# A change to a kernel

A Trainium2 kernel in raw Bass. Each change is traced through the code before it is run; then its result is given, and at the end why.

## The inputs

From the reference program:

~~~python
kernel_name = 'mk_prb_d1_jaxref_r2_24aaca'
_drawn_inputs = setup_inputs
def setup_inputs(seed: int=0):
    np.random.seed(seed)
    _w = jnp.asarray
    def _L0_attn_setup():
        import jax, jax.numpy as jnp
        import numpy as np
        EMB = 512
        HEADS = 16
        HEAD_DIM = EMB // HEADS
        key = jax.random.key(seed)
        ks = jax.random.split(key, 5)
        B, N = (2, 1024)
        x = jax.random.normal(ks[0], (B, N, EMB), dtype=jnp.float32)
        lim_qkv = 1.0 / np.sqrt(EMB)
        qkv_w = jax.random.uniform(ks[1], (3 * EMB, EMB), minval=-lim_qkv, maxval=lim_qkv, dtype=jnp.float32)
        qkv_b = jax.random.uniform(ks[2], (3 * EMB,), minval=-lim_qkv, maxval=lim_qkv, dtype=jnp.float32)
        proj_w = jax.random.uniform(ks[3], (EMB, EMB), minval=-lim_qkv, maxval=lim_qkv, dtype=jnp.float32)
        proj_b = jax.random.uniform(ks[4], (EMB,), minval=-lim_qkv, maxval=lim_qkv, dtype=jnp.float32)
        return {'x': x, 'qkv_w': qkv_w, 'qkv_b': qkv_b, 'proj_w': proj_w, 'proj_b': proj_b}
    _L0_attn_in = _L0_attn_setup()
    def _L0_ffn_setup():
        import jax, jax.numpy as jnp
        import numpy as np
        TOP_K = 2
        key = jax.random.key(seed)
        ks = jax.random.split(key, 6)
        B, S, D, E = (8, 2048, 512, 8)
        s = 1.0 / np.sqrt(D)
        return {'x': jax.random.normal(ks[0], (B, S, D), dtype=jnp.float32), 'Wr': jax.random.normal(ks[1], (D, E), dtype=jnp.float32) * s, 'br': jnp.zeros((E,), dtype=jnp.float32), 'W1': jax.random.normal(ks[2], (E, D, D), dtype=jnp.float32) * s, 'b1': jnp.zeros((E, D), dtype=jnp.float32), 'W2': jax.random.normal(ks[3], (E, D, D), dtype=jnp.float32) * s, 'b2': jnp.zeros((E, D), dtype=jnp.float32)}
    _L0_ffn_in = _L0_ffn_setup()
    _d = {'L0_attn_x': _L0_attn_in['x'], 'L0_attn_qkv_w': _L0_attn_in['qkv_w'], 'L0_attn_qkv_b': _L0_attn_in['qkv_b'], 'L0_attn_proj_w': _L0_attn_in['proj_w'], 'L0_attn_proj_b': _L0_attn_in['proj_b'], 'L0_ffn_Wr': _L0_ffn_in['Wr'], 'L0_ffn_br': _L0_ffn_in['br'], 'L0_ffn_W1': _L0_ffn_in['W1'], 'L0_ffn_b1': _L0_ffn_in['b1'], 'L0_ffn_W2': _L0_ffn_in['W2'], 'L0_ffn_b2': _L0_ffn_in['b2']}
    _x0 = _d['L0_attn_x']
    _d['L0_attn_x'] = jax.random.normal(jax.random.fold_in(jax.random.key(seed), 1), (4, 2048, 512), dtype=_x0.dtype)
    del _x0
    return _d
def setup_inputs(seed=0):
    import zlib
    import numpy as np
    out = dict(_drawn_inputs(seed))
    spreads = {'L0_ffn_br': (0.0, 0.1), 'L0_ffn_b1': (0.0, 0.1), 'L0_ffn_b2': (0.0, 0.1)}
    factors = {'L0_attn_qkv_w': 3.531, 'L0_attn_qkv_b': 4.175, 'L0_attn_proj_b': 3.037}
    for name, (base, spread) in spreads.items():
        noise = np.random.default_rng([zlib.crc32(name.encode()), seed]).standard_normal(out[name].shape)
        drawn = base * np.exp(spread * noise) if base else spread * noise
        out[name] = jnp.asarray(drawn.astype(out[name].dtype))
    for name, factor in factors.items():
        out[name] = (out[name] * factor).astype(out[name].dtype)
    return out
~~~

## The kernel

This version passes the check below. Parts that the changes do not touch are left out, as marked.

~~~python
import concourse.bass as bass
from concourse import mybir
from collections import namedtuple
from contextlib import ExitStack
F32 = mybir.dt.float32
F32R = mybir.dt.float32r
U32 = mybir.dt.uint32
ALU = mybir.AluOpType
ACT = mybir.ActivationFunctionType
AX = mybir.AxisListType
P = 128
B, N, C = 4, 2048, 512
H, D = 16, 32
E = 8
EPS = 1e-5
SCALE = float(D) ** -0.5
CC = C // P
TOK = 512
NCH = N // TOK
TT = TOK // P
HQ = H // 4
NQ = B * HQ
KT = N // P
def since(base, count):
    return max(base + count, 0) if isinstance(base, int) else base + count
Front = namedtuple("Front", "at space ident ident_ok ones unit_max row_max shift head_ld q_ld unit_ready bank_read max_done rows_ready "
                            "shift_done shift_ld ones_ok")
def next_place(nc):
    return -(-nc.sbuf_base // 32) * 32
def front_keys(front):
    return front.space[0:3 * D + 1, 0:4 * N].rearrange("p (h n) -> p h n", n=N)
def front_queries(front, qc):
    at = 4 * N + qc * 4 * TOK
    return front.space[0:3 * D + 1, at:at + 4 * TOK].rearrange("p (h n) -> p h n", n=TOK)
def dense_stage(nc, front, x, x0, wqkvT, qk_bT, v_b, wr, br, w1, b1T, w2, b2, proj_b, qh_d, ql_d, kh_d, kl_d, v_d, y_d):
    NW = 3 * C
    WP = 2 * C
    ORDER = ["qk"] * 8 + ["v"] * 4 + ["h", "h", "t"] * 4
    PER = {k: ORDER.count(k) for k in ("qk", "v", "h", "t")}
    ctx = ExitStack()
    with ctx:
        def sb(name, shape, dt):
            return ctx.enter_context(nc.sbuf_tensor(name, shape, dt))
        def sem(name):
            return ctx.enter_context(nc.semaphore(name))
        wq_flat = [front.space[:, i * CC * NW:(i + 1) * CC * NW] for i in range(2)]
        wq_hi, wq_lo = (w.rearrange("p (c n) -> p c n", n=NW) for w in wq_flat)
# ... lines 48 to 54 stand in the diff
        h_hi = sb("h_hi", [P, 2, TOK], F32R)
        h_lo = sb("h_lo", [P, 2, TOK], F32R)
        qk_hi = sb("qk_hi", [P, 2, TOK], F32R)
        qk_lo = sb("qk_lo", [P, 2, TOK], F32R)
        v_out = sb("v_out", [P, 2, C], F32)
        y_out = sb("y_out", [P, 2, C], F32)
        x_res = sb("x_res", [P, 2, C], F32)
        v_bias = sb("v_bias", [P, C], F32)
        p_bias = sb("p_bias", [P, C], F32)
        y_bias = sb("y_bias", [P, C], F32)
        qk_bias = sb("qk_bias", [P, 8], F32)
        b1_sb = sb("b1_sb", [P, 2, CC], F32)
        ident, ident_ok = front.ident, front.ident_ok
# ... lines 68 to 77 left out
        br_sb = sb("br_sb", [B, E], F32)
        score = sb("score", [B, E], F32)
        top = sb("top", [B, E], F32)
        top_i = sb("top_i", [B, E], U32)
# ... lines 82 to 87 stand in the diff
        stage_ld = [sem(f"stage_ld{i}") for i in range(2)]
        flat_ld = [sem(f"flat_ld{i}") for i in range(3)]
        w_hi_done, w_lo_done = sem("w_hi_done"), sem("w_lo_done")
        x_ld = [sem(f"x_ld{i}") for i in range(TT)]
        ln_step, var_summed, var_ready, rstd_done, ln_done = sem("ln_step"), sem("var_summed"), sem("var_ready"), sem("rstd_done"), sem("ln_done")
        ready = {k: sem(f"{k}_ready") for k in ("qk", "v", "h", "t")}
        t_hi, t_lo = sem("t_hi"), sem("t_lo")
        qk_hi_done, qk_lo_done = sem("qk_hi_done"), sem("qk_lo_done")
        v_done, gelu_done, h_hi_done, h_lo_done, h_used = (
            sem(n) for n in ("v_done", "gelu_done", "h_hi_done", "h_lo_done", "h_used"))
        emptied = {"qk": qk_lo_done, "v": v_done, "h": gelu_done, "t": t_lo}
        o_ready, y_added, y_done = sem("o_ready"), sem("y_added"), sem("y_done")
        qk_st = [sem(f"qk_st{i}") for i in range(2)]
        v_st = [sem(f"v_st{i}") for i in range(2)]
        y_st = [sem(f"y_st{i}") for i in range(2)]
        res_ld = [sem(f"res_ld{i}") for i in range(2)]
        b1_ld, bias_half, bias_done = sem("b1_ld"), sem("bias_half"), sem("bias_done")
        NPRE = CC * NW // WP
        NEXP = 2 * 2 * CC * C // WP
# ... lines 107 to 129 left out
                return o_ready, b * NCH * TT + i * TT
            return h_used, since(b * NCH * 7, i * 7 + max(j - 1, 0))
        def bank_of_t(n):
            return n if n < TT else (8 + 4 + 3 * (n % TT) + 2) % 4
# ... lines 134 to 144 stand in the diff
                sp.dma_start(x0_sb, x0).then_inc(x0_ld, 16)
                for t in range(TT):
                    sp.dma_start(xt[:, t, :], x[t * P:(t + 1) * P, :]).then_inc(x_ld[t], 16)
                sp.dma_start(wr_sb[:, :, :], wr.rearrange("(c p) e -> p c e", p=P)).then_inc(const_ld, 16)
# ... lines 149 to 159 left out
                for t in range(TT):
                    sp.wait_ge(ready["t"], t + 1)
                    sp.dma_start(xt[:, t, :], x[TOK + t * P:TOK + (t + 1) * P, :]).then_inc(x_ld[t], 16)
# ... lines 163 to 165 left out
                def load_piece(b, pick, m):
                    e, mat, c2 = m // 4, m // 2 % 2, m % 2
                    sp.wait_ge(w_lo_done, b * NEXP + NPRE + m - 1)
                    src = (w1, w2)[mat][bass.ds(pick[e], 1), c2 * 2 * P:(c2 + 1) * 2 * P, :]
                    sp.dma_start(stage[:, m % 2, :].rearrange("p (c n) -> p c n", n=C),
# ... lines 171 to 176 stand in the diff
                        sp.wait_ge(qk_st[i], B * NCH * 4 * 32)
                    for qc in range(2):
# ... lines 179 to 185 stand in the diff
                def turn(b, last):
                    def load_first_bias(pick):
                        sp.wait_ge(gelu_done, b * NCH * PER["h"])
                        for e in range(2):
                            sp.dma_start(b1_sb[:, e, :], b1T[bass.ds(pick[e], 1), :, :].rearrange("a p c -> (a p) c")).then_inc(b1_ld, 16)
                    def load_second_bias(pick):
                        sp.wait_ge(y_added, b * NCH * TT)
                        for e in range(2):
# ... lines 194 to 199 stand in the diff
                            sp.wait_ge(qk_lo_done, b * NCH * 8 + i * 8 + m + 1)
                            sp.dma_start(hi_d[bass.ds(b * HQ + m % 4, 1), :, dst].rearrange("a p n -> (a p) n"),
                                         qk_hi[:, m % 2, :].bitcast(F32)).then_inc(qk_st[m % 2], 16)
                            sp.dma_start(lo_d[bass.ds(b * HQ + m % 4, 1), :, dst].rearrange("a p n -> (a p) n"),
                                         qk_lo[:, m % 2, :].bitcast(F32)).then_inc(qk_st[m % 2], 16)
# ... lines 205 to 211 left out
                        for t in range(TT):
                            sp.wait_ge(v_done, b * NCH * TT + i * TT + t + 1)
# ... lines 214 to 223 left out
                        if not (last and i >= NCH - 2):
                            for t in range(TT):
                                sp.wait_ge(ready["t"], b * NCH * TT + i * TT + TT + t + 1)
                                sp.dma_start(xt[:, t, :], x[bass.ds(tok + 2 * TOK + t * P, P), :]).then_inc(x_ld[t], 16)
# ... lines 228 to 236 left out
                        for t in range(TT):
                            if i == 0 and t < 2:
                                sp.wait_ge(bias_half, b + 1)
                            else:
                                sp.wait_ge(y_added, b * NCH * TT + i * TT + t - 1)
# ... lines 242 to 251 left out
                sp.dma_start(front_queries(front, 0)[3 * D:3 * D + 1, :, :].bitcast(F32), front.shift[:, :].bitcast(F32)).then_inc(front.shift_ld, 16)
                for i in range(2):
                    sp.wait_ge(qk_st[i], B * NCH * 4 * 32)
# ... lines 255 to 257 left out
            def _(pool):
                pool.memset(ident[:, :], 0.0).then_inc(zeroed, 1)
                pool.wait_ge(zeroed, 1)
                pool.affine_select(out=ident[:, :], in_=ident[:, :], compare_op=ALU.not_equal, fill=1.0, base=0,
                                   pattern=[[-1, P]], channel_multiplier=1).then_inc(ident_ok, 1)
                def inverse_deviation(rows, cols, count):
                    pool.wait_ge(var_ready, count)
                    pool.tensor_tensor(rstd[0:rows, 0:cols], var_eps[0:rows, 0:cols], minus_half[0:rows, 0:cols],
# ... lines 266 to 271 left out
                def turn(b, last):
                    for i in range(NCH):
                        if not (last and i == NCH - 1):
                            inverse_deviation(P, TT, b * NCH + i + 3)
                        for j in range(8):
# ... lines 277 to 281 left out
                            if last and i == NCH - 1 and 2 <= j < 6:
                                pool.wait_ge(ready["v"], B * NCH * TT)
                                pool.wait_ge(h_lo_done, b * NCH * 8 + n + 1)
                                pool.memset(front_keys(front)[3 * D:3 * D + 1, j - 2, :].bitcast(F32), 1.0).then_inc(front.ones_ok, 1)
                                pool.wait_ge(front.ones_ok, j)
                        for t in range(TT):
# ... lines 288 to 290 left out
                            pool.wait_ge(y_added, b * NCH * TT + n + 1)
# ... lines 292 to 295 left out
            def _(act):
                def transposed_hi(b, n, s, t):
                    act.wait_ge(ready["t"], b * NCH * TT + n + 1)
                    act.activation(xnT_hi[:, s, :, t * P:(t + 1) * P],
                                   rot[bank_of_t(n)][:, :].rearrange("p (c n) -> p c n", n=P), ACT.Copy).then_inc(t_hi, 1)
                def expert(b, m):
                    act.wait_ge(stage_ld[m % 2], 16 * (2 if m % 2 else 1) + 16 * (NEXP // 2 * b + m // 2 + 1))
                    if not is_first(b):
                        if m < 2:
                            act.wait_ge(ready["h"], b * NCH * 8 - 4)
                        elif m < 4:
                            act.wait_ge(h_used, b * NCH * 7 - 3)
                        elif m < 6:
                            act.wait_ge(ready["h"], b * NCH * 8)
# ... lines 310 to 313 left out
                for k in range(NPRE):
# ... lines 315 to 318 left out
                    act.activation(wq_hi[:, :, k * PW:(k + 1) * PW], pre_place[k], ACT.Copy).then_inc(w_hi_done, 1)
                def turn(b, last):
                    for i in range(NCH):
                        for m in range(8):
                            n = i * 8 + m
                            act.wait_ge(ready["qk"], b * NCH * 8 + n + 1)
                            if n == 0:
                                act.wait_ge(const_ld, 80)
                            act.wait_ge(qk_st[m % 2], since(b * NCH * 4 * 32, (n // 2) * 32))
                            act.activation(qk_hi[:, m % 2, :], rot[m % 4][:, :], ACT.Identity,
# ... lines 329 to 333 left out
                        for j in range(8):
# ... lines 335 to 337 left out
                            act.wait_ge(ready["h"], b * NCH * 8 + n + 1)
                            act.wait_ge(h_lo_done, since(b * NCH * 8, n - 1))
                            act.activation(h_f[:, j % 2, :], rot[bank_of_h(j, last and i == NCH - 1)][:, :], ACT.Gelu,
                                           bias=b1_sb[:, j // 4, j % 4:j % 4 + 1]).then_inc(gelu_done, 1)
# ... lines 342 to 351 left out
                act.wait_ge(front.rows_ready, 1)
                act.activation(front.shift[:, :], rot[0][0:4 * TT, 0:P], ACT.Copy, scale=-1.0).then_inc(front.shift_done, 1)
            @block.vector
            def _(dve):
                dve.wait_ge(x0_ld, 16)
                def combine(rows, cols, stepped, count):
                    r, c = slice(0, rows), slice(0, cols)
# ... lines 359 to 363 left out
                    dve.scalar_tensor_tensor(out=mean_gap[r, c], in0=mean_gap[r, c], scalar=C / 4.0, in1=mean_gap[r, c],
# ... lines 365 to 369 left out
                    dve.tensor_scalar(var_eps[r, c], var_eps[r, c], 1.0 / C, EPS, ALU.mult, ALU.add).then_inc(var_ready, 1)
# ... lines 371 to 384 left out
                def transposed_lo(b, n, s, t):
                    dve.wait_ge(t_hi, b * NCH * TT + n + 1)
                    dst = slice(t * P, (t + 1) * P)
                    dve.tensor_tensor(xnT_lo[:, s, :, dst], rot[bank_of_t(n)][:, :].rearrange("p (c n) -> p c n", n=P),
                                      xnT_hi[:, s, :, dst].bitcast(F32), ALU.subtract).then_inc(t_lo, 1)
# ... lines 390 to 396 stand in the diff
                                             scalar=0.5 if m // 2 % 2 else 1.0,
                                             in1=we_flat[0][:, m * WP:(m + 1) * WP].bitcast(F32),
                                             op0=ALU.mult, op1=ALU.subtract).then_inc(w_lo_done, 1)
# ... lines 400 to 407 left out
                dve.tensor_copy(x0T[:, :, :], rot[0][:, 0:CC * B].rearrange("p (c b) -> p c b", b=B)).then_inc(x0_sbd, 1)
                for t in range(TT):
                    norm_apply(0, 0, t)
                for k in range(NPRE):
# ... lines 412 to 415 left out
                    dve.tensor_tensor(wq_lo[:, :, k * PW:(k + 1) * PW], pre_place[k],
                                      wq_hi[:, :, k * PW:(k + 1) * PW].bitcast(F32), ALU.subtract).then_inc(w_lo_done, 1)
                    if k == 2:
                        dve.wait_ge(x0_sc, 1)
                        dve.wait_ge(const_ld, 80)
                        dve.tensor_tensor(score[:, :], acc[0][0:B, 0:E], br_sb[:, :], ALU.add).then_inc(x0_step, 1)
# ... lines 422 to 433 left out
                def turn(b, last):
                    for i in range(NCH):
                        for m in range(8):
                            n = i * 8 + m
                            dve.wait_ge(qk_hi_done, b * NCH * 8 + n + 1)
                            dve.wait_ge(qk_st[m % 2], since(b * NCH * 4 * 32, (n // 2) * 32))
                            dve.scalar_tensor_tensor(out=qk_lo[:, m % 2, :], in0=rot[m % 4][:, :], scalar=qk_bias[:, m:m + 1],
                                                     in1=qk_hi[:, m % 2, :].bitcast(F32), op0=ALU.add,
                                                     op1=ALU.subtract).then_inc(qk_lo_done, 1)
                            if i == 0 and is_first(b) and m in FIRST_M:
# ... lines 444 to 449 stand in the diff
                                elif m == 5:
                                    norm_combine(b, i + 1)
                                elif m >= 6:
                                    norm_apply(b, i + 1, 2 * (m - 6))
                                    norm_apply(b, i + 1, 2 * (m - 6) + 1)
                        for t in range(TT):
                            n = i * TT + t
# ... lines 457 to 462 stand in the diff
                            if end:
                                units(first_unit(j), UNITS[j][0])
                            dve.wait_ge(gelu_done, b * NCH * 8 + n + 1)
                            dve.wait_ge(*used_hidden(b, i, j))
# ... lines 467 to 472 stand in the diff
                                expert_lo(b, FIRST_J[j])
                            if i == 0 and not is_first(b) and j in LATE_J:
                                expert_lo(b, LATE_J[j])
# ... lines 476 to 479 left out
                        for t in range(TT):
                            n = i * TT + t
                            dve.wait_ge(o_ready, b * NCH * TT + n + 1)
                            dve.wait_ge(res_ld[t % 2], b * (NCH * TT // 2 + 1) * 16 + (n // 2 + 2) * 16)
# ... lines 484 to 495 stand in the diff
            def _(pe):
                pe.wait_ge(ident_ok, 1)
                pe.wait_ge(x0_norm, 1)
                for c in range(CC):
                    last_op = pe.transpose(rot[0][:, c * B:(c + 1) * B], x0_sb[:, c * P:(c + 1) * P], ident[0:B, 0:B])
                last_op.then_inc(x0_tr, 1)
                pe.wait_ge(x0_sbd, 1)
                def transpose_tile(b, n, t):
                    pe.wait_ge(ln_done, b * NCH * TT + n + 1)
                    for c in range(CC):
                        op = pe.transpose(rot[bank_of_t(n)][:, c * P:(c + 1) * P], xt[:, t, c * P:(c + 1) * P], ident[:, :])
                    op.then_inc(ready["t"], 1)
                def split_product(out, pairs, start, stop):
                    for k, ((lh, ll), (rh, rl)) in enumerate(pairs):
                        pe.matmul(out, lh, rh, start=start and k == 0, stop=False)
                        pe.matmul(out, lh, rl, start=False, stop=False)
                        op = pe.matmul(out, ll, rh, start=False, stop=stop and k == len(pairs) - 1)
                    return op
                for t in range(TT):
                    transpose_tile(0, t, t)
                pe.wait_ge(const_ld, 80)
                for c in range(CC):
                    last_op = pe.matmul(acc[0][0:B, 0:E], x0T[:, c, :], wr_sb[:, c, :], start=(c == 0), stop=(c == CC - 1))
# ... lines 519 to 534 stand in the diff
                        if j < 8:
                            if j < 2:
                                pe.wait_ge(v_done, B * NCH * TT - 3 + j)
                            else:
                                pe.wait_ge(gelu_done, B * NCH * 8 - 8 + j - 1)
                            e, cols = j // 4, slice(j % 4 * P, (j % 4 + 1) * P)
                            for c in range(CC):
                                op = split_product(rot[bank_of_h(j, True)][:, :], [((we_hi[:, e, 0, c, cols], we_lo[:, e, 0, c, cols]),
                                                                                    (xnT_hi[:, s, c, :], xnT_lo[:, s, c, :]))], c == 0, c == CC - 1)
                                if UNITS[j][0]:
                                    unit(n + c)
                            op.then_inc(ready["h"], 1)
                        n += UNITS[j][0]
                        if j > 0:
# ... lines 549 to 557 stand in the diff
                                                   k == 0, k == 7)
                                if k == 7:
                                    op.then_inc(o_ready, 1)
                                elif t == TT - 1:
# ... lines 562 to 574 stand in the diff
                        pe.wait_ge(t_hi, b * NCH * TT + (i + 1) * TT)
                        pe.wait_ge(t_lo, b * NCH * TT + (i + 1) * TT)
                        u = 0
                        for m in range(8):
                            if i == 0 and is_first(b):
                                pe.wait_ge(w_lo_done, m * P // PW + 1)
# ... lines 581 to 596 stand in the diff
                            continue
                        for j in range(9):
                            if j < 8:
                                if i == 0:
                                    pe.wait_ge(w_lo_done, b * NEXP + NPRE + j // 4 * 4 + 2)
                                pe.wait_ge(*used_bank(b, i, u, last))
                                e, cols = j // 4, slice(j % 4 * P, (j % 4 + 1) * P)
                                split_product(rot[u % 4][:, :], [((we_hi[:, e, 0, c, cols], we_lo[:, e, 0, c, cols]), (xnT_hi[:, s, c, :], xnT_lo[:, s, c, :]))
                                                                 for c in range(CC)], True, True).then_inc(ready["h"], 1)
# ... lines 606 to 611 left out
                            if j > 0:
# ... lines 613 to 617 left out
                                for t in range(TT):
                                    if k == 0 and i == 0 and is_first(b):
                                        pe.wait_ge(x0_step, 1)
                                    if k == 0:
                                        pe.wait_ge(y_added, since(b * NCH * TT, i * TT + t + 1 - TT))
                                    rows = slice(t * P, (t + 1) * P)
                                    op = split_product(acc[t][:, :], [((h_hi[:, k % 2, rows], h_lo[:, k % 2, rows]),
# ... lines 625 to 632 left out
def attention_stage(nc, front, qh_d, ql_d, kh_d, kl_d, v_d, inv_d, o_d, proj_wT, y_d, out):
    R = 3 * D
    QC = N // TOK
    UN = 4 * TT * (N // 512)
    NP = KT // 2
    QR = 4 * TOK // P
# ... lines 639 to 651 left out
    with ctx:
        def sb(name, shape, dt):
            return ctx.enter_context(nc.sbuf_tensor(name, shape, dt))
        def sem(name):
            return ctx.enter_context(nc.semaphore(name))
        keys1_at = next_place(nc)
        keys1 = sb("k_x1", [P, 4, N], F32R)
        queries_at = next_place(nc)
        queries = [sb(f"q_x{i}", [P, 4, TOK], F32R) for i in range(2, QC)]
        k_x = [front_keys(front), keys1[0:R + 1, :, :]]
        q_x = [front_queries(front, i) for i in range(2)] + [q[0:R + 1, :, :] for q in queries]
        v_sb = [sb(f"v_sb{i}", [P, KT, P], F32) for i in range(2)]
        p_sb = sb("p_sb", [P, SLOTS, 4, TOK], F32)
        p_pair = sb("p_pair", [P, 4, 4, TOK], F32)
        ident, ones, unit_max, row_max, shift = front.ident, front.ones, front.unit_max, front.row_max, front.shift
        o_raw = sb("o_raw", [P, TOK], F32)
        sum_raw = sb("sum_raw", [P, TOK], F32)
        o_inv = sb("o_inv", [P, TOK], F32)
        sum_t = sb("sum_t", [P, QR], F32)
        inv_t = sb("inv_t", [P, QR], F32)
        st_ps = [ctx.enter_context(nc.psum_tensor(f"st_ps{i}", [P, TOK], F32)) for i in range(SB)]
        mx_ps = [ctx.enter_context(nc.psum_tensor(f"mx_ps{i}", [P, 512], F32)) for i in range(RING)]
        o_ps = ctx.enter_context(nc.psum_tensor("o_ps", [P, TOK], F32))
        def old_keys(piece):
            return front.space[:, piece * CC * TOK:(piece + 1) * CC * TOK].rearrange("p (c n) -> p c n", n=TOK)
        def unrounded(name, at):
            return nc.alloc_sbuf_tensor_at(name, [P, CC, TOK], F32, offset=at)[:, :, :]
        piece = CC * TOK * 4
# ... lines 680 to 688 left out
        w_ld, w_hi_done, w_lo_done = sem("w_ld"), sem("w_hi_done_c"), sem("w_lo_done_c")
        first_ld, first_hi, last_joined = sem("first_ld"), sem("first_hi"), sem("last_joined")
        o_ld = [sem(f"o_ld{i}") for i in range(NCH)]
        y_ld = [sem(f"y_ld{i}") for i in range(NCH)]
        out_st = [sem(f"out_st{i}") for i in range(NCH)]
        hi_done, lo_done, prod_done, out_added = sem("hi_done"), sem("lo_done"), sem("prod_done"), sem("out_added")
        k_ld = [sem(f"k_ld{i}") for i in range(2)]
        q_ld = front.q_ld
        v_ld = [sem(f"v_ld{i}") for i in range(2)]
        shift_ld, o_st = front.shift_ld, sem("o_st")
        ones_ok, unit_ready, bank_read, max_done = front.ones_ok, front.unit_ready, front.bank_read, front.max_done
        st_ready, rows_ready = sem("st_ready"), front.rows_ready
        pv_done, sum_done = sem("pv_done"), sem("sum_done")
        exp_done, o_copied, shift_done = sem("exp_done"), sem("o_copied"), front.shift_done
        inv_done, o_done = sem("inv_done"), sem("o_done")
        pair_done, joined = sem("pair_done"), sem("joined")
        sum_ld, inv_st, inv_ld = sem("sum_ld"), sem("inv_st"), sem("inv_ld")
# ... lines 706 to 710 left out
        FIRST = sum(s.count("U") for s in STEPS[AHEAD:])
        PARTS_AT = [at for _, _, _, at in PARTS]
        FILLS = [(j, i, step) for j in range(NP) for i, step in enumerate(STEPS[j]) if step in "UTZ"]
        PLACE = {(j, i): p for p, (j, i, _) in enumerate(FILLS)}
        PLACES = -(-len(FILLS) // RING) * RING
        TURNED = [p for p, (_, _, step) in enumerate(FILLS) if step == "T"][0]
        UNIT_PLACE = [p for p, (j, _, step) in enumerate(FILLS) if step == "U" and j >= AHEAD]
# ... lines 718 to 759 left out
        with nc.Block() as block:
            @block.sync
            def _(sp):
                def load_keys(it, u, h, part):
                    sp.dma_start(k_x[u][part * D:(part + 1) * D, h, :].bitcast(F32),
                                 (kh_d, kh_d, kl_d)[part][it, h * D:(h + 1) * D, :]).then_inc(k_ld[u], 16)
# ... lines 766 to 768 left out
                def load_query_part(it, qc, part):
                    src = (qh_d, ql_d, qh_d)[part]
                    sp.dma_start(q_x[qc][part * D:(part + 1) * D, :, :].bitcast(F32),
                                 src[it, :, qc * TOK:(qc + 1) * TOK].rearrange("(h d) n -> d h n", d=D)).then_inc(q_ld[qc], 16)
# ... lines 773 to 779 left out
                def spread_sums(read):
                    sp.wait_ge(bank_read, read)
                    sp.dma_start(sum_t[:, :], sum_raw[0:P:D, :]).then_inc(sum_ld, 16)
# ... lines 783 to 785 left out
                def spread_inverse(count):
# ... lines 787 to 789 left out
                    for h in range(4):
                        sp.dma_start(o_inv[h * D:(h + 1) * D, :], inv_d[h, :].partition_broadcast(D)).then_inc(inv_ld, 16)
# ... lines 792 to 800 left out
                def turn(L, first, last):
                    for g in range(G):
                        u, qc = g // QC, g % QC
# ... lines 804 to 817 left out
                        def load_out(part, score):
                            sp.wait_ge(st_ready, L * G * SK + g * SK + score)
                            rows = slice(part * P, (part + 1) * P)
                            if qc == 0:
                                sp.dma_start(w_f[:, part, :], proj_wT[rows, :]).then_inc(w_ld, 16)
                            elif qc == 1:
                                sp.dma_start(o_first[:, part, :], o_d[part, :, 0:TOK]).then_inc(first_ld, 16)
                            elif qc == 2:
                                sp.wait_ge(pv_done, (L * G + QC) * KT)
                                sp.dma_start(y_in[0][:, part, :], y_d[rows, :]).then_inc(y_ld[0], 16)
                            else:
                                sp.dma_start(o_in[1][:, part, :], o_d[part, :, TOK:2 * TOK]).then_inc(o_ld[1], 16)
# ... lines 830 to 850 left out
                def load_o(b, i):
                    sp.dma_start(o_in[i], o_d[bass.ds(b * HQ, HQ), :, i * TOK:(i + 1) * TOK].rearrange("q p n -> p q n")).then_inc(o_ld[i], 16)
                def load_y(b, i):
                    sp.dma_start(y_in[i], y_d[bass.ds(b * N + i * TOK, TOK), :].rearrange("(t p) n -> p t n", p=P)).then_inc(y_ld[i], 16)
                def store_out(b, i):
                    sp.wait_ge(out_added, b * NCH * TT + (i + 1) * TT)
                    sp.dma_start(out[bass.ds(b * N + i * TOK, TOK), :].rearrange("(t p) n -> p t n", p=P), y_in[i]).then_inc(out_st[i], 16)
# ... lines 858 to 955 left out
            def _(act):
                def turn_shift(count):
                    act.wait_ge(rows_ready, count)
# ... lines 959 to 1007 left out
            def _(dve):
                def unit(base, n):
                    dve.wait_ge(unit_ready, base + n + 1)
                    dve.reduce_max(unit_max[:, n // 4, n % 4:n % 4 + 1], mx_ps[UNIT_PLACE[n] % RING][:, :], AX.X).then_inc(bank_read, 1)
                def rows(count, read):
                    dve.wait_ge(bank_read, read)
                    dve.wait_ge(rows_ready, count - 1)
                    dve.reduce_max(row_max[:, :], unit_max[:, :, :], AX.X).then_inc(max_done, 1)
                def gather(groups, at, place, read):
                    dve.wait_ge(sum_done, groups * NS + PARTS_BY[at])
                    if at == PARTS_AT[0]:
                        if not (isinstance(groups, int) and groups == 0):
                            dve.wait_ge(sum_ld, groups * 16)
                        dve.tensor_copy(sum_raw[:, :], mx_ps[place % RING][:, :]).then_inc(bank_read, 1)
                    else:
                        dve.wait_ge(bank_read, read)
                        dve.tensor_tensor(sum_raw[:, :], mx_ps[place % RING][:, :], sum_raw[:, :], ALU.add).then_inc(bank_read, 1)
# ... lines 1025 to 1091 left out
                def turn(L, first, last):
                    for g in range(G):
                        for j in range(NP):
# ... lines 1095 to 1100 left out
                            units = 0
                            for i, step in enumerate(STEPS[j]):
                                if step == "U":
                                    n, units = unit_at(j, i), units + 1
                                    if not (last and g + ahead >= G):
                                        if n == 0:
                                            dve.wait_ge(max_done, L * G + g + 2)
# ... lines 1108 to 1150 left out
            def _(pe):
                def emptied(L, g, place, first, last):
                    if place - RING == TURNED:
                        pe.wait_ge(shift_done, L * G + g + 2)
                    elif not (first and reads(g, place - RING, first, last) == 0):
                        pe.wait_ge(bank_read, read_count(L, g, place - RING, first, last))
                def unit(n, u, qc):
                    h, t, kc = n // (4 * TT), n // 4 % TT, n % 4
                    pe.matmul(mx_ps[UNIT_PLACE[n] % RING][:, :], q_x[qc][0:R, h, t * P:(t + 1) * P], k_x[u][0:R, h, kc * 512:(kc + 1) * 512],
                              start=True, stop=True).then_inc(unit_ready, 1)
# ... lines 1161 to 1163 left out
                def values(L, n, u, kt):
                    pe.wait_ge(exp_done, L * G * SK + 4 * n + 4)
                    for h in range(4):
                        rows = slice(h * D, (h + 1) * D)
# ... lines 1168 to 1182 left out
                def out_product(i, t, n, bank):
                    c, rows = n // 3, slice(t * P, (t + 1) * P)
# ... lines 1185 to 1206 left out
                def turn(L, first, last):
                    for g in range(G):
                        u, qc = g // QC, g % QC
# ... lines 1210 to 1288 left out
def block_kernel(nc, x, qkv_wT, qk_bT, v_b, proj_wT, proj_b, wr, br, w1, b1T, w2, b2, out):
    def scratch(name, shape):
        return nc.dram_tensor(name, shape, F32, kind="Internal").ap()
    qh_d, ql_d, kh_d, kl_d, o_d = (scratch(n, (NQ, P, N)) for n in ("q_hi_d", "q_lo_d", "k_hi_d", "k_lo_d", "o_d"))
# ... lines 1293 to 1298 left out
    with ctx:
        front = Front(at=next_place(nc),
                      space=ctx.enter_context(nc.sbuf_tensor("front", [P, 4 * N + 2 * 4 * TOK], F32R)),
                      ident=ctx.enter_context(nc.sbuf_tensor("ident", [P, P], F32)),
                      ident_ok=ctx.enter_context(nc.semaphore("ident_ok")),
                      unit_max=ctx.enter_context(nc.sbuf_tensor("unit_max", [P, 4 * TT, N // 512], F32)),
                      row_max=ctx.enter_context(nc.sbuf_tensor("row_max", [P, 4 * TT], F32)),
                      ones=ctx.enter_context(nc.sbuf_tensor("ones", [P, D], F32)),
                      shift=ctx.enter_context(nc.sbuf_tensor("shift", [4 * TT, P], F32R)),
                      rows_ready=ctx.enter_context(nc.semaphore("rows_ready")),
                      shift_done=ctx.enter_context(nc.semaphore("shift_done")),
                      shift_ld=ctx.enter_context(nc.semaphore("shift_ld")),
                      head_ld=[ctx.enter_context(nc.semaphore(f"head_ld{i}")) for i in range(4)],
                      q_ld=[ctx.enter_context(nc.semaphore(f"q_ld{i}")) for i in range(N // TOK)],
                      unit_ready=ctx.enter_context(nc.semaphore("unit_ready")),
                      bank_read=ctx.enter_context(nc.semaphore("bank_read")),
                      max_done=ctx.enter_context(nc.semaphore("max_done")),
                      ones_ok=ctx.enter_context(nc.semaphore("ones_ok")))
# ... lines 1317 to 1345 left out
~~~

## The check

Each version is built for the chip and then run in the instruction-level simulator with its race detector on. The run must end, and the outputs must be finite and agree with the reference within bounds. A version can fail by a data race, a semaphore race, a deadlock, NaN or inf, wrong values, a read of memory that it has not written, or a refusal by the build. The simulator fills memory that was never written with NaN and refuses most reads of bytes that still belong to an earlier tile.

## Change 1, to the kernel above

~~~diff
--- before.py
+++ after.py
@@ -48,7 +48,9 @@
         we_hi = sb("we_hi", [P, 2, 2, CC, C], F32R)
         we_lo = sb("we_lo", [P, 2, 2, CC, C], F32R)
         stage = sb("stage", [P, 2, WP], F32)
+        xt_at = next_place(nc)
         xt = sb("xt", [P, TT, C], F32)
+        old_xt = nc.alloc_sbuf_tensor_at("old_xt", [P, N], F32R, offset=xt_at)
         xnT_hi = sb("xnT_hi", [P, 2, CC, TOK], F32R)
         xnT_lo = sb("xnT_lo", [P, 2, CC, TOK], F32R)
         h_f = sb("h_f", [P, 2, TOK], F32)
@@ -82,6 +84,7 @@
         top_row = sb("top_row", [1, B * E], U32)
         rot = [ctx.enter_context(nc.psum_tensor(f"rot{i}", [P, 512], F32)) for i in range(4)]
         acc = [ctx.enter_context(nc.psum_tensor(f"acc{i}", [P, 512], F32)) for i in range(TT)]
+        early_ld = [sem(f"early_ld{i}") for i in range(3)]
         const_ld, x0_ld, row_ld, zeroed = (sem(n) for n in ("const_ld", "x0_ld", "row_ld", "zeroed"))
         x0_norm, x0_tr, x0_sbd, x0_sc, x0_step, x0_top = (
             sem(n) for n in ("x0_norm", "x0_tr", "x0_sbd", "x0_sc", "x0_step", "x0_top"))
@@ -134,11 +137,21 @@
         def bank_of_h(j, end):
             return j % 2 if end else (8 + 4 + 3 * (j // 2) + j % 2) % 4
         UN = 4 * TT * (N // 512)
-        UNITS = [(0, 0)] * 3 + [(4, 8)] * 5 + [(0, 4)]
+        EARLY_HEADS = 2
+        EARLY_UNITS = EARLY_HEADS * UN // 4
+        UNITS_OF = [0] * 2 + [4] * 6 + [2] * 4
         AHEAD_UNITS = 16
-        assert sum(sum(u) for u in UNITS) == UN
+        UNITS = [(0, 0)] * 3 + [(2, 6)] * 5 + [(0, 8)]
+        TURN_AT = 8
+        assert sum(UNITS_OF) == EARLY_UNITS and sum(sum(u) for u in UNITS) == UN - EARLY_UNITS + AHEAD_UNITS
         def first_unit(j):
-            return sum(sum(u) for u in UNITS[:j])
+            return EARLY_UNITS + sum(sum(u) for u in UNITS[:j])
+        def unit_bank(n):
+            return acc[n % 4] if n < EARLY_UNITS else rot[2 + n % 2]
+        assert first_unit(TURN_AT - 1) == UN
+        free = NCH % 2
+        early_q = xnT_lo[0:3 * D, free, :, :]
+        early_k = [xnT_hi[0:3 * D, free, :, :].rearrange("p c n -> p (c n)"), old_xt[0:3 * D, :]]
         with nc.Block() as block:
             @block.sync
             def _(sp):
@@ -171,6 +184,17 @@
                                  src.rearrange("a (c p) n -> (a p) c n", p=P)).then_inc(stage_ld[m % 2], 16)
                 for m in range(2):
                     load_piece(0, picked(0), m)
+                def load_early():
+                    for i in range(2):
+                        sp.wait_ge(qk_st[i], NCH * 4 * 32)
+                    sp.wait_ge(ready["h"], B * NCH * 8 - 8)
+                    sp.wait_ge(ready["t"], B * NCH * TT)
+                    for part, src in enumerate((qh_d, ql_d, qh_d)):
+                        sp.dma_start(early_q[part * D:(part + 1) * D, :, :].bitcast(F32),
+                                     src[0, :, 0:TOK].rearrange("(h d) n -> d h n", d=D)).then_inc(early_ld[2], 16)
+                    for h in range(EARLY_HEADS):
+                        for part, src in enumerate((kh_d, kh_d, kl_d)):
+                            sp.dma_start(early_k[h][part * D:(part + 1) * D, :].bitcast(F32), src[0, h * D:(h + 1) * D, :]).then_inc(early_ld[h], 16)
                 def load_front():
                     sp.wait_ge(ready["v"], B * NCH * TT)
                     for i in range(2):
@@ -179,7 +203,7 @@
                         for part, src in enumerate((qh_d, ql_d, qh_d)):
                             sp.dma_start(front_queries(front, qc)[part * D:(part + 1) * D, :, :].bitcast(F32),
                                          src[0, :, qc * TOK:(qc + 1) * TOK].rearrange("(h d) n -> d h n", d=D)).then_inc(front.q_ld[qc], 16)
-                        for h in range(2 * qc, 2 * qc + 2):
+                        for h in range(EARLY_HEADS * (1 - qc), EARLY_HEADS * (1 - qc) + 2):
                             for part, src in enumerate((kh_d, kh_d, kl_d)):
                                 sp.dma_start(front_keys(front)[part * D:(part + 1) * D, h, :].bitcast(F32),
                                              src[0, h * D:(h + 1) * D, :]).then_inc(front.head_ld[h], 16)
@@ -194,6 +218,8 @@
                             sp.dma_start(x_res[:, e, :], b2[bass.ds(pick[e], 1), :].rearrange("a n -> (a n)").partition_broadcast(P)).then_inc(res_ld[e], 16)
                     for i in range(NCH):
                         tok = b * N + i * TOK
+                        if last and i == NCH - 1:
+                            load_early()
                         for m in range(8):
                             hi_d, lo_d = ((qh_d, ql_d), (kh_d, kl_d))[m // 4]
                             dst = slice(i * TOK, (i + 1) * TOK)
@@ -390,7 +416,7 @@
                 def units(start, count):
                     for n in range(start, start + count):
                         dve.wait_ge(front.unit_ready, n + 1)
-                        dve.reduce_max(front.unit_max[:, n % UN // 4, n % 4:n % 4 + 1], rot[2 + n % 2][:, :], AX.X).then_inc(front.bank_read, 1)
+                        dve.reduce_max(front.unit_max[:, n % UN // 4, n % 4:n % 4 + 1], unit_bank(n)[:, :], AX.X).then_inc(front.bank_read, 1)
                 def expert_lo(b, m):
                     dve.wait_ge(w_hi_done, NEXP * b + NPRE + m + 1)
                     dve.scalar_tensor_tensor(out=we_flat[1][:, m * WP:(m + 1) * WP], in0=stage[:, m % 2, :],
@@ -444,6 +470,8 @@
                                 expert_lo(b, FIRST_M[m])
                             if i == 0 and not is_first(b) and m in LATE_M:
                                 expert_lo(b, LATE_M[m])
+                            if last and i == NCH - 1:
+                                units(sum(UNITS_OF[:m]), UNITS_OF[m])
                             if not (last and i == NCH - 1):
                                 if 1 <= m < 5:
                                     norm_stats(b, i + 1, m - 1)
@@ -457,6 +485,8 @@
                             dve.wait_ge(ready["v"], b * NCH * TT + n + 1)
                             dve.wait_ge(v_st[t % 2], since(b * NCH * TT // 2 * 16, (n // 2) * 16))
                             dve.tensor_tensor(v_out[:, t % 2, :], rot[t % 4][:, :], v_bias[:, :], ALU.add).then_inc(v_done, 1)
+                            if last and i == NCH - 1:
+                                units(sum(UNITS_OF[:8 + t]), UNITS_OF[8 + t])
                         end = last and i == NCH - 1
                         for j in range(8):
                             n = i * 8 + j
@@ -467,6 +497,10 @@
                             dve.tensor_copy(h_hi[:, j % 2, :], h_f[:, j % 2, :]).then_inc(h_hi_done, 1)
                             if end:
                                 units(first_unit(j) + UNITS[j][0], UNITS[j][1])
+                            if end and j == TURN_AT - 2:
+                                dve.wait_ge(front.bank_read, UN)
+                                dve.reduce_max(front.row_max[:, :], front.unit_max[:, :, :], AX.X).then_inc(front.max_done, 1)
+                                dve.wait_ge(front.max_done, 1)
                             if j % 2 and not (last and i == NCH - 1):
                                 transposed_lo(b, i * TT + TT + j // 2, (i + 1) % 2, j // 2)
                             if i == 0 and is_first(b) and j in FIRST_J:
@@ -484,12 +518,7 @@
                             dve.wait_ge(y_st[t % 2], since(b * NCH * TT // 2 * 16, (n // 2) * 16))
                             dve.tensor_tensor(y_out[:, t % 2, :], acc[t][:, :], x_res[:, t % 2, :], ALU.add).then_inc(y_added, 1)
                             if end:
-                                units(first_unit(8) + t, 1)
-                        if end:
-                            dve.wait_ge(front.bank_read, UN)
-                            dve.reduce_max(front.row_max[:, :], front.unit_max[:, :, :], AX.X).then_inc(front.max_done, 1)
-                            dve.wait_ge(front.max_done, 1)
-                            units(UN, AHEAD_UNITS)
+                                units(first_unit(8) + UNITS[8][1] // TT * t, UNITS[8][1] // TT)
                 for b in range(B):
                     turn(b, b == B - 1)
             @block.tensor
@@ -519,16 +548,35 @@
                 last_op.then_inc(x0_sc, 1)
                 def unit(n):
                     qc, h, t, kc = n // UN, n % UN // (4 * TT), n // 4 % TT, n % 4
-                    if n % UN == 0:
+                    early = n < EARLY_UNITS
+                    if n == 0:
+                        pe.wait_ge(early_ld[2], 48)
+                    if n == EARLY_UNITS or n == UN:
                         pe.wait_ge(front.q_ld[qc], 48)
                     if n % (4 * TT) == 0:
-                        pe.wait_ge(front.head_ld[h], 48)
-                    if n < 2:
-                        pe.wait_ge(v_done, B * NCH * TT - 1 + n)
+                        pe.wait_ge(early_ld[h] if early else front.head_ld[h], 48)
+                    if n < 4:
+                        pe.wait_ge(y_added, B * NCH * TT - 2 * TT + n + 1)
+                    elif early:
+                        pe.wait_ge(front.bank_read, n - 3)
+                    elif n < EARLY_UNITS + 2:
+                        pe.wait_ge(v_done, B * NCH * TT - 1 + n - EARLY_UNITS)
                     else:
                         pe.wait_ge(front.bank_read, n - 1)
-                    pe.matmul(rot[2 + n % 2][:, :], front_queries(front, qc)[0:3 * D, h, t * P:(t + 1) * P],
-                              front_keys(front)[0:3 * D, h, kc * 512:(kc + 1) * 512], start=True, stop=True).then_inc(front.unit_ready, 1)
+                    queries = early_q if early else front_queries(front, qc)
+                    keys = early_k[h] if early else front_keys(front)[0:3 * D, h, :]
+                    pe.matmul(unit_bank(n)[:, :], queries[0:3 * D, h, t * P:(t + 1) * P], keys[:, kc * 512:(kc + 1) * 512],
+                              start=True, stop=True).then_inc(front.unit_ready, 1)
+                def with_units(out, pairs, u):
+                    n = sum(UNITS_OF[:u])
+                    for c in range(CC):
+                        op = split_product(out, pairs[c:c + 1], c == 0, c == CC - 1)
+                        if c < CC - 1:
+                            for k in range(UNITS_OF[u] * c // CC, UNITS_OF[u] * (c + 1) // CC):
+                                unit(n + k)
+                    for k in range(UNITS_OF[u] * (CC - 1) // CC, UNITS_OF[u]):
+                        unit(n + k)
+                    return op
                 def last_hidden(s):
                     for j in range(9):
                         n = first_unit(j)
@@ -549,9 +597,13 @@
                             k = j - 1
                             pe.wait_ge(h_hi_done, B * NCH * 8 - 8 + k + 1)
                             pe.wait_ge(h_lo_done, B * NCH * 8 - 8 + k + 1)
+                            if j == TURN_AT:
+                                pe.wait_ge(front.max_done, 1)
+                                pe.wait_ge(gelu_done, B * NCH * 8 - 1)
+                                pe.transpose(rot[0][0:4 * TT, 0:P], front.row_max[:, :], ident[:, :]).then_inc(front.rows_ready, 1)
                             for t in range(TT):
-                                if k == 0:
-                                    pe.wait_ge(y_added, B * NCH * TT - 2 * TT + t + 1)
+                                if k == 0 and t == 0:
+                                    pe.wait_ge(front.bank_read, EARLY_UNITS)
                                 rows = slice(t * P, (t + 1) * P)
                                 op = split_product(acc[t][:, :], [((h_hi[:, k % 2, rows], h_lo[:, k % 2, rows]),
                                                                    (we_hi[:, k // 4, 1, k % 4, :], we_lo[:, k // 4, 1, k % 4, :]))],
@@ -562,13 +614,8 @@
                                     op.then_inc(h_used, 1)
                                 for m in range(UNITS[j][1] * t // TT, UNITS[j][1] * (t + 1) // TT):
                                     unit(n + m)
-                    for n in range(UN, UN + 2):
-                        unit(n)
-                    pe.wait_ge(front.max_done, 1)
-                    pe.wait_ge(gelu_done, B * NCH * 8 - 1)
-                    pe.transpose(rot[0][0:4 * TT, 0:P], front.row_max[:, :], ident[:, :]).then_inc(front.rows_ready, 1)
-                    for n in range(UN + 2, UN + AHEAD_UNITS):
-                        unit(n)
+                    for h in range(4):
+                        pe.wait_ge(front.head_ld[h], 48)
                 def turn(b, last):
                     for i in range(NCH):
                         s = i % 2
@@ -581,16 +628,22 @@
                             if m > 0:
                                 pe.wait_ge(*used_bank(b, i, u, last))
                             cols = slice(m * P, (m + 1) * P)
-                            split_product(rot[u % 4][:, :], [((wq_hi[:, c, cols], wq_lo[:, c, cols]), (xnT_hi[:, s, c, :], xnT_lo[:, s, c, :]))
-                                                             for c in range(CC)], True, True).then_inc(ready["qk"], 1)
+                            pairs = [((wq_hi[:, c, cols], wq_lo[:, c, cols]), (xnT_hi[:, s, c, :], xnT_lo[:, s, c, :])) for c in range(CC)]
+                            if last and i == NCH - 1:
+                                with_units(rot[u % 4][:, :], pairs, u).then_inc(ready["qk"], 1)
+                            else:
+                                split_product(rot[u % 4][:, :], pairs, True, True).then_inc(ready["qk"], 1)
                             u += 1
                         if i == 0 and is_first(b):
                             pe.wait_ge(w_lo_done, NPRE)
                         for t in range(TT):
                             pe.wait_ge(*used_bank(b, i, u, last))
                             rows = slice(t * P, (t + 1) * P)
-                            split_product(rot[u % 4][:, :], [((xnT_hi[:, s, c, rows], xnT_lo[:, s, c, rows]), (wq_hi[:, c, 2 * C:], wq_lo[:, c, 2 * C:]))
-                                                             for c in range(CC)], True, True).then_inc(ready["v"], 1)
+                            pairs = [((xnT_hi[:, s, c, rows], xnT_lo[:, s, c, rows]), (wq_hi[:, c, 2 * C:], wq_lo[:, c, 2 * C:])) for c in range(CC)]
+                            if last and i == NCH - 1:
+                                with_units(rot[u % 4][:, :], pairs, u).then_inc(ready["v"], 1)
+                            else:
+                                split_product(rot[u % 4][:, :], pairs, True, True).then_inc(ready["v"], 1)
                             u += 1
                         if last and i == NCH - 1:
                             last_hidden(s)
~~~

### Trace

1. The hunks in order:
   - `old_xt` aliases `xt` (F32R, [P,2048]).
   - Three semaphores `early_ld` are added.
   - New constants `EARLY_UNITS`, `UNITS_OF`, `UNITS`, `TURN_AT`; new `unit_bank`, `early_q` (in `xnT_lo` slot 0) and `early_k` (in `xnT_hi` slot 0 and `old_xt`).
   - SP gets `load_early`; `load_front` swaps its head order; `load_early` is called at the last chunk.
   - DVE `units` reads `unit_bank(n)`. It is called after each last-chunk qk and v piece; the row maximum moves to j = 6, and the tail units change.
   - PE `unit` gets new waits and banks, and `with_units` is new. The row transpose moves to j = 8, the acc wait becomes a `bank_read` wait, and the qk and v products of the last chunk interleave units.

2. Constants. UN = 4·4·4 = 64 and EARLY_UNITS = 2·64//4 = 32. `UNITS_OF` sums to 6·4 + 4·2 = 32. `UNITS` sums to 5·8 + 8 = 48 = 64 − 32 + 16. `first_unit(3)` = 32, `first_unit(4)` = 40, `first_unit(7)` = 64. Every assert holds.

3. Is `old_xt` the same bytes as `xt`? `xt` is 4·512·4 = 8192 bytes per partition and `old_xt` is 2048·4 = 8192, placed at `next_place(nc)` taken just before `xt`, as `keys1_at` is taken. The overlay adds no space.

4. Are the early destinations free? `free` = 0, and the last chunk i = 3 uses s = 1. SP waits `ready["h"]` ≥ 128 − 8 = 120, which is the end of the chunk 2 hidden products, the last readers of slot 0. The transposes run ahead only into slot 1 for chunk 3, and none follow. For `xt`, `ready["t"]` ≥ 64 covers all 4 + 15·4 transposes. Both destinations are released by matmul completions.

5. Are the early sources written? Each `qk_st[i]` gains 4·32 = 128 per chunk, so 512 closes batch 0. The later stores on that semaphore are issued only after ACT and DVE waited for the preceding ones, so 512 is not reached by a mixture. Group 0 holds q at m = 0 and k at m = 4, which are index 0 of `qh_d` and `kh_d`. The copies are DRAM to SBUF with three parts of 16, so 48 is the full count for each `early_ld`.

6. Can SP block at `load_early`? Its chunk 2 tail already waits `y_added` up to 48 + 8 + 3 − 1 = 58, beyond the 120 hidden products. Chunk 2 work needs no unit, so there is no cycle.

7. Early units on PE. Unit 0 waits `early_ld[2]`, `early_ld[0]` and `y_added` ≥ 57, which is the chunk 2 evacuation of `acc[0]`; units 1 to 3 wait 58 to 60. Unit 4 waits `bank_read` ≥ 1, the read of unit 0 from `acc[0]`. Unit 31 waits 28, the read of unit 27 from `acc[3]`. Each wait frees the right bank.

8. `with_units` trips. At u = 2 there are 4 units: 0, 1, 2 inside the c loop, then unit 3 after the last product. At u = 3, units 4 to 7 wait 1 to 4, and DVE reads 0 to 3 after `qk_lo` of m = 2, which needs only the increment on the product matmul ahead of unit 3. At u = 8 the count is 2: c = 0 none, c = 1 unit 24, c = 2 none, then unit 25. PE and DVE both total 32. The units write other banks than the open accumulation in `rot[u % 4]`, so their `start=True` does not clear its bits; the Trainium skill's PSUM page limits that clearing to the output's bank.

9. Hand-over to `rot`. Unit 32 waits `v_done` ≥ 63, which is v tile t = 2 in `rot[10 % 4]` = `rot[2]`; unit 33 waits 64 for `rot[3]`. Unit 32 is head 2, and `load_front` now sends heads 2 and 3 with qc = 0. The `acc` products at k = 0 wait `bank_read` ≥ 32. These counts match.

10. Unit counts in `last_hidden`, j = 3, where `UNITS[3]` = (2, 6). The hidden product loop is unchanged: `for c in range(CC):` ... `if UNITS[j][0]:` `unit(n + c)`. Does it emit 2 units? The test is only for non-zero, and CC = 4, so it emits units 32, 33, 34, 35. Under the old (4, 8) that matched the count. Then `n += UNITS[j][0]` sets n = 34. No hunk covers those lines, since the neighbouring hunks stop at old line 534 and resume at 549.

11. The second part has 6 units: t = 0 gives m = 0, t = 1 gives 1 and 2, t = 2 gives 3, t = 3 gives 4 and 5. These are units 34 to 39. Units 34 and 35 are therefore issued twice: PE increments `unit_ready` 10 times for this j, and DVE consumes 8.

12. Does a wait order the second unit 34? DVE runs `units(32, 2)`, then waits for gelu of j = 3, copies `h_hi`, and runs `units(34, 6)`. Its read of unit 34 waits `unit_ready` ≥ 35, which the first unit 34 already satisfies. The second unit 34 waits `bank_read` ≥ 33, which is the read of unit 32. On PE it also follows `h_hi_done` and `h_lo_done` for k = 2, that is, work of j = 2. Neither wait includes DVE's read of unit 34, and that read does not wait for the 37th `unit_ready`. A PE write and a DVE read of `rot[2]` are thus unordered. The skill's PSUM page says two engines on one bank and quadrant at once raise a collision, even though the rewritten value here is the same.

13. The surplus also displaces later waits. DVE's read of unit 36 waits `unit_ready` ≥ 37, which the repeated unit 34 supplies, so `rot[2]` may be read before or during the true unit 36 write. The surplus grows by 2 at each j from 3 to 7, reaching 10.

14. Could this hang first? The first unit 35 waits `bank_read` ≥ 34, and DVE supplies it from units 32 and 33 before its gelu wait. `ready["h"]` sits on the product matmul ahead of that unit. Surplus increments only satisfy ≥ waits sooner, so no stop precedes the race. All these increments come from PE in order, so the semaphore itself has a single ordered writer.

15. Remaining place: the row maximum at j = 6 follows unit 63, and the `rot[0]` transpose at j = 8 waits `gelu_done` ≥ 127, the j = 6 evacuation of bank 0. The intended ordering is sound, though the surplus makes the maxima before it unreliable.

16. Weighing: the early loads and early units hold. The repeated units 34 and 35 are emitted on every schedule, and the unordered PE write and DVE read of `rot[2]` at j = 3 come ahead of any output comparison. Wrong maxima would be a later effect. The forecast is a data race on PSUM.

Verdict before the run: it fails with a data race (chance of passing: 3 in 100).

### Result

The version failed with a data race.

~~~text
PsumBankConflict: PSUM bank conflict (core 0): DVE READ(rot2) and the earlier PE WRITE(rot2) both use PSUM bank 2, partitions 0-31, and nothing orders them: the earlier instruction is PE instruction #5560 and engine DVE is only synchronized with PE instructions through #5555.
Prior Instruction I-11424 :  PE Matmult wait:S[bank_read]>=33 out=[dt.float32@rot2_set:[[512, 128], [1, 512]]] in=[dt.float32r@front_set+5120:[[12288, 96], [1, 512]], dt.float32r@front_set+9216:[[12288, 96], [1, 128]]] start_tensor_calc=True stop_tensor_calc=True tile_size=(128, 128) tile_position=(0, 0)  update:S[unit_ready]++1
Current Instruction I-4855 : DVE TensorReduce wait:S[unit_ready]>=35 out=[dt.float32@unit_max_set+34:[[64, 128], [1, 1]]] in=[dt.float32@rot2_set:[[512, 128], [1, 512]]] op=AluOpType.max axis=AxisListType.X  update:S[bank_read]++1
~~~

## Why change 1 failed

Another version passed the same check. Against the failing version:

~~~diff
--- before.py
+++ after.py
@@ -589,8 +589,8 @@
                             for c in range(CC):
                                 op = split_product(rot[bank_of_h(j, True)][:, :], [((we_hi[:, e, 0, c, cols], we_lo[:, e, 0, c, cols]),
                                                                                     (xnT_hi[:, s, c, :], xnT_lo[:, s, c, :]))], c == 0, c == CC - 1)
-                                if UNITS[j][0]:
-                                    unit(n + c)
+                                for k in range(UNITS[j][0] * c // CC, UNITS[j][0] * (c + 1) // CC):
+                                    unit(n + k)
                             op.then_inc(ready["h"], 1)
                         n += UNITS[j][0]
                         if j > 0:
~~~

The unchanged loop in `last_hidden` has `if UNITS[j][0]:` `unit(n + c)` inside `for c in range(CC):`. It tests only for non-zero, so it emits 4 units. With the old `(4, 8)` that was the right count; with the new `(2, 6)` it is not.

At j = 3, `first_unit(3)` is 32, so PE issues units 32 to 35. Then `n += UNITS[j][0]` gives 34, and the second part issues 34 to 39. DVE counts 2 + 6.

The message fits unit 34: `S[bank_read]>=33` is `n - 1`, the key offset 5120 is 2·2048 + 2·512, and DVE writes column 34 after `S[unit_ready]>=35`. The first unit 34 already meets that wait. The repeated unit 34 is instruction #5560: DVE's gelu wait for j = 3 synchronizes it through the last hidden product matmul, #5555, after which PE issues unit 35, three `acc[0]` matmuls and the repeated unit 34. On `bank_read` it waits only for the read of unit 32, so nothing orders its write of `rot2` against DVE's read.

The repair's `for k in range(...)` emits `UNITS[j][0]` units, here one at c = 1 and one at c = 3. PE and DVE counts agree again, which cures the cause.

The deciding rule, that a `unit_ready` count must name one unit, comes from the code. A chip could be harmed: the Trainium skill's PSUM page says a TensorE write and a VectorE read at once on one bank and quadrant raise `PSUM_COLLISION` and mostly corrupt the read. Not run there.

The trace in hindsight. The forecast was right, by the right cause. Steps 10 to 12 decided it: 4 units emitted against 2 counted, units 34 and 35 issued twice, and the read of unit 34 released by the first copy. The message shows exactly that pair of waits, 33 and 35, on `rot2`.

The sums 32, 48 and 64, the 10 increments against 8 reads at j = 3, and the surplus of 10 after j = 7 all hold.

The result settles that no hang came before the conflict. The displaced reads from unit 36 on, and the unreliable maxima of steps 13 and 15, are not run. They follow from the same surplus, so the passing version has neither.

To carry over. When a change alters a table of counts, check every loop that consumes it, including loops outside the diff: a test for non-zero over a fixed trip count is right only while every non-zero entry equals that count, here `CC`.
